# Two-layer graph attention over 1354 nodes with MLP and layer norms

A Trainium2 kernel in raw Bass, and a series of changes to it. Each change is traced through the code, then its result is given.

The kernel runs five phases in order (`prep`, `layer0`, `between`, `layer1`, `tail`), each in its own `nc.Block()` with its own semaphores, and the engines meet at a barrier where a block ends. `prep` transposes weights and features, encodes the adjacency, scatters ones into `edge_dram` and projects queries and keys. `layer0` and `layer1` loop over 11 tiles of 128 nodes and 8 heads: the vector engine masks scores and takes maxima, the scalar engine applies `Exp`, and the tensor engine computes scores (in `layer0`), transposes probabilities and sums into `Y` or `O`. Inside a phase only semaphore counts order the engines; in the loops of these two phases each wait's count is computed from the tile index `t` and, where it applies, the head `h` or a running link number. `tail` applies the ELU, a four-layer MLP, the residual and the last layer norm.

## The inputs

The reference program's inputs, by name, type and shape:

~~~text
x: float32 [1354, 512]
adj: float32 [1354, 1354]
L0_gnn_rel_pair_index: int32 [10000, 2]
L0_gnn_Wq: float32 [512, 512]
L0_gnn_bq: float32 [512]
L0_gnn_Wk: float32 [512, 512]
L0_gnn_bk: float32 [512]
L1_gnn_W: float32 [8, 512, 64]
L1_gnn_a1: float32 [8, 64]
L1_gnn_a2: float32 [8, 64]
L1_gnn_W1: float32 [256, 512]
L1_gnn_b1: float32 [256]
L1_gnn_W2: float32 [128, 256]
L1_gnn_b2: float32 [128]
L1_gnn_W3: float32 [256, 128]
L1_gnn_b3: float32 [256]
L1_gnn_W4: float32 [512, 256]
L1_gnn_b4: float32 [512]
~~~

## The kernel

This version passes the check below.

~~~python
from contextlib import ExitStack
import concourse.bass as bass
from concourse import mybir
ALU = mybir.AluOpType
ACT = mybir.ActivationFunctionType
F32 = mybir.dt.float32
BF16 = mybir.dt.bfloat16
I32 = mybir.dt.int32
U32 = mybir.dt.uint32
AX_X = mybir.AxisListType.X
P = 128
N = 1354
NT = (N + P - 1) // P
NFULL = N // P
LAST = N - NFULL * P
NP = NT * P
D = 512
FT = D // P
HEADS = 8
DK = D // HEADS
EDGES = 10000
EROWS = 125
ECOLS = EDGES // EROWS
CH = [(c, min(512, N - c)) for c in range(0, N, 512)]
TG = [(t, min(4, NT - t)) for t in range(0, NT, 4)]
BIG = 3.0e38
NEG = 9.0e15
EPS = 1.0e-5
def width(t):
    return LAST if t == NT - 1 else P
def program(nc, x, adj, rel, Wq, bq, Wk, bk, W, a1, a2, W1, b1, W2, b2, W3, b3, W4, b4, out, edge_dram, dvec_dram):
    with ExitStack() as ctx:
        def sb(name, shape, dt=F32):
            return ctx.enter_context(nc.sbuf_tensor(name, shape, dt))
        code = sb("code", [P, NT, NP], BF16)
        nodes = sb("nodes", [P, NT, D])
        featT = sb("featT", [P, FT, NP])
        x1 = sb("x1", [P, NT, D])
        qk = sb("qk", [P, 2, FT, NP])
        wcat = sb("wcat", [P, FT, D])
        va = sb("va", [P, FT, 2 * HEADS])
        w1T = sb("w1T", [P, FT, 2 * P])
        w2T = sb("w2T", [P, 2, P])
        w3T = sb("w3T", [P, 2 * P])
        w4T = sb("w4T", [P, 2, D])
        b4bc = sb("b4bc", [P, D])
        bias = sb("bias", [P, 16])
        ident = sb("ident", [P, P])
        stat = sb("stat", [P, 4, NT])
        esd = sb("esd", [P, NT, 2 * HEADS])
        small = sb("small", [P, 64])
        work = sb("work", [P, 8800])
        erow = small[:, 0:1]
        wh = nodes
        hT1 = featT[:, :, :].rearrange("p f n -> p (f n)")[:, 0:NT * D].rearrange("p (t d) -> p t d", t=NT)
        dbc = qk[:, :, :, :].rearrange("p a f n -> p (a f n)")[:, 0:HEADS * N].rearrange("p (h n) -> p h n", h=HEADS)
        def sem(stack, name):
            return stack.enter_context(nc.semaphore(name))
        prep(nc, sem, locals())
        layer0(nc, sem, locals())
        between(nc, sem, locals())
        layer1(nc, sem, locals())
        tail(nc, sem, locals())
def prep(nc, sem, v):
    x, adj, rel, out = v["x"], v["adj"], v["rel"], v["out"]
    code, nodes, featT, x1, qk, wcat, va = (v[k] for k in ("code", "nodes", "featT", "x1", "qk", "wcat", "va"))
    bias, ident, work, b4bc = v["bias"], v["ident"], v["work"], v["b4bc"]
    edge_dram = v["edge_dram"]
    x1f = x1[:, :, :].rearrange("p t d -> p (t d)")
    qnat = work[:, 0:2048].rearrange("p (t f) -> p t f", t=FT)
    knat = work[:, 2048:4096].rearrange("p (t f) -> p t f", t=FT)
    qTw = work[:, 4096:6144].rearrange("p (t o) -> p t o", t=FT)
    kTw = work[:, 6144:8192].rearrange("p (t o) -> p t o", t=FT)
    adjt = [x1f[:, 0:N], x1f[:, 1408:1408 + N]]
    w1n = x1f[:, 2816:3840].rearrange("p (t f) -> p t f", t=2)
    w2n = x1f[:, 3840:4096]
    w3n = x1f[:, 4096:4352].rearrange("p (t f) -> p t f", t=2)
    w4n = x1f[:, 4352:5376].rearrange("p (t f) -> p t f", t=4)
    w1T, w2T, w3T, w4T = v["w1T"], v["w2T"], v["w3T"], v["w4T"]
    with ExitStack() as ctx:
        def S(name):
            return sem(ctx, name)
        qkf = qk[:, :, :, :].rearrange("p a f n -> p (a f n)")
        zeros = qkf[:, 0:N]
        abc = qkf[:, 2048:3072].rearrange("p (k d) -> p k d", k=2)
        prod = qkf[:, 3072:3584]
        brow = ctx.enter_context(nc.sbuf_tensor("brow", [13, P], F32))
        pair = ctx.enter_context(nc.sbuf_tensor("pair", [EROWS, 2 * ECOLS], I32))
        ef = ctx.enter_context(nc.sbuf_tensor("ef", [EROWS, 4, ECOLS], F32))
        eidx = ctx.enter_context(nc.sbuf_tensor("eidx", [EROWS, ECOLS], I32))
        onesc = ctx.enter_context(nc.sbuf_tensor("onesc", [EROWS, 1], F32))
        TP = ctx.enter_context(nc.psum_tensor("TP", [P, 4, 512], F32))
        QP = ctx.enter_context(nc.psum_tensor("QP", [P, 2, 512], F32))
        x_in, wqk_in, wcat_in, a_in, mlp_in, bias_in, rel_in = (S(n) for n in (
            "x_in", "wqk_in", "wcat_in", "a_in", "mlp_in", "bias_in", "rel_in"))
        adj_in = [S("adj_in0"), S("adj_in1")]
        padded, zero_done, ident_set, ident_done = S("padded"), S("zero_done"), S("ident_set"), S("ident_done")
        zeroed, scattered, index_done = S("zeroed"), S("scattered"), S("index_done")
        tp_full, tp_used, qp_full, qp_used = S("tp_full"), S("tp_used"), S("qp_full"), S("qp_used")
        code_done, dve_chain, va_done = S("code_done"), S("dve_chain"), S("va_done")
        jobs = []
        for src, dst in ((qnat, qTw), (knat, kTw)):
            for f in range(FT):
                jobs.append(("wqk", [src[:, t, f * P:(f + 1) * P] for t in range(FT)], dst[:, f, :]))
        for f in range(FT):
            for t0, k in TG:
                jobs.append(("x", [nodes[:, t, f * P:(f + 1) * P] for t in range(t0, t0 + k)],
                             featT[:, f, t0 * P:(t0 + k) * P]))
        for f in range(FT):
            jobs.append(("mlp", [w1n[:, t, f * P:(f + 1) * P] for t in range(2)], w1T[:, f, :]))
        for f in range(2):
            jobs.append(("mlp", [w2n[:, f * P:(f + 1) * P]], w2T[:, f, :]))
        jobs.append(("mlp", [w3n[:, t, :] for t in range(2)], w3T[:, :]))
        for f in range(2):
            jobs.append(("mlp", [w4n[:, t, f * P:(f + 1) * P] for t in range(4)], w4T[:, f, :]))
        jobs.append(("bias", [brow[:, :]], bias[:, 0:13]))
        qkjobs = [(a, o, c, w) for a in range(2) for o in range(FT) for c, w in ((0, 512), (512, 512), (1024, 384))]
        block = ctx.enter_context(nc.Block())
        @block.sync
        def _(sp):
            sp.dma_start(qnat, v["Wq"].rearrange("(t p) f -> p t f", p=P)).then_inc(wqk_in, 16)
            sp.dma_start(knat, v["Wk"].rearrange("(t p) f -> p t f", p=P)).then_inc(wqk_in, 16)
            sp.wait_ge(padded, 1)
            sp.dma_start(nodes[:, 0:NFULL, :], x[0:NFULL * P, :].rearrange("(t p) f -> p t f", p=P)).then_inc(x_in, 16)
            sp.dma_start(nodes[0:LAST, NFULL, :], x[NFULL * P:N, :]).then_inc(x_in, 16)
            for name, c, k in (("bq", 0, 4), ("bk", 4, 4), ("b1", 8, 2), ("b2", 10, 1), ("b3", 11, 2)):
                sp.dma_start(brow[c:c + k, :], v[name].rearrange("(t p) -> t p", p=P)).then_inc(bias_in, 16)
            for t in range(FT):
                sp.dma_start(wcat[:, t, :].rearrange("p (h d) -> p h d", h=HEADS),
                             v["W"][:, t * P:(t + 1) * P, :].rearrange("h p d -> p h d")).then_inc(wcat_in, 16)
            for t in range(NT):
                if t >= 2:
                    sp.wait_ge(code_done, t - 1)
                sp.dma_start(adjt[t % 2][0:width(t), :], adj[t * P:t * P + width(t), :]).then_inc(adj_in[t % 2], 16)
        @block.scalar
        def _(act):
            act.dma_start(pair[:, :], rel.rearrange("(p c) k -> p (c k)", p=EROWS)).then_inc(rel_in, 16)
            act.dma_start(w1n, v["W1"].rearrange("(t p) f -> p t f", p=P)).then_inc(mlp_in, 16)
            act.dma_start(w2n, v["W2"]).then_inc(mlp_in, 16)
            act.dma_start(w3n, v["W3"].rearrange("(t p) f -> p t f", p=P)).then_inc(mlp_in, 16)
            act.dma_start(w4n, v["W4"].rearrange("(t p) f -> p t f", p=P)).then_inc(mlp_in, 16)
            act.dma_start(b4bc[:, :], v["b4"].rearrange("(a d) -> a d", a=1).to_broadcast([P, D])
                          ).then_inc(mlp_in, 16)
            for k, name in enumerate(("a1", "a2")):
                act.dma_start(abc[:, k, :], v[name].rearrange("(a h) d -> a (h d)", a=1).to_broadcast([P, D])
                              ).then_inc(a_in, 16)
            act.wait_ge(zero_done, 1)
            for t in range(NT):
                act.dma_start(edge_dram[t * P:(t + 1) * P, :], zeros).then_inc(zeroed, 16)
            for n, (_, blocks, dst) in enumerate(jobs):
                act.wait_ge(tp_full, n + 1)
                nc.scalar.copy(dst, TP[:, n % 4, 0:dst.shape[-1]]).then_inc(tp_used, 1)
            act.wait_ge(tp_used, len(jobs))
            act.wait_ge(va_done, 1)
            act.wait_ge(zeroed, 16 * NT)
            for n, (a, o, c, w) in enumerate(qkjobs):
                act.wait_ge(qp_full, n + 1)
                nc.scalar.activation(qk[:, a, o, c:c + w], QP[:, n % 2, 0:w], ACT.Identity,
                                     bias=bias[:, 4 * a + o:4 * a + o + 1]).then_inc(qp_used, 1)
            act.wait_ge(mlp_in, 80)
        @block.gpsimd
        def _(pool):
            nc.gpsimd.memset(ident[:, :], 0.0).then_inc(ident_set, 1)
            pool.wait_ge(ident_set, 1)
            nc.gpsimd.affine_select(out=ident[:, :], in_=ident[:, :], compare_op=ALU.not_equal, fill=1.0, base=0,
                                    pattern=[[-1, P]], channel_multiplier=1).then_inc(ident_done, 1)
            pool.wait_ge(zeroed, 16 * NT)
            pool.wait_ge(index_done, 1)
            for c in range(ECOLS):
                pool.wait_ge(scattered, 16 * c)
                nc.gpsimd.indirect_dma_start(
                    out=edge_dram.rearrange("a (b k) -> (a b) k", k=1),
                    out_offset=bass.IndirectOffsetOnAxis(ap=eidx[:, c:c + 1].bitcast(U32), axis=0),
                    in_=onesc[:, 0:1], in_offset=None, bounds_check=N * N - 1, oob_is_err=False).then_inc(scattered, 16)
            pool.wait_ge(scattered, 16 * ECOLS)
        @block.vector
        def _(dve):
            links = [0]
            def link(ins):
                links[0] += 1
                ins.then_inc(dve_chain, 1)
                dve.wait_ge(dve_chain, links[0])
            nc.vector.memset(zeros, 0.0).then_inc(zero_done, 1)
            nc.vector.memset(nodes[64:P, NFULL, :], 0.0).then_inc(padded, 1)
            link(nc.vector.memset(code[:, :, :], 0.0))
            nc.vector.memset(onesc[:, :], 1.0)
            dve.wait_ge(rel_in, 16)
            both = pair[:, :].rearrange("p (c k) -> p k c", k=2)
            for k in range(2):
                link(nc.vector.tensor_copy(ef[:, k, :], both[:, k, :]))
                link(nc.vector.tensor_scalar(ef[:, 2, :], ef[:, k, :], 0.0, float(N), ALU.is_lt, ALU.mult))
                link(nc.vector.tensor_tensor(ef[:, k, :], ef[:, k, :], ef[:, 2, :], ALU.add))
            link(nc.vector.tensor_tensor(ef[:, 2, :], ef[:, 0, :], ef[:, 1, :], ALU.not_equal))
            for k in range(2):
                for lim, op in ((0.0, ALU.is_ge), (float(N), ALU.is_lt)):
                    link(nc.vector.scalar_tensor_tensor(ef[:, 2, :], ef[:, k, :], lim, ef[:, 2, :], op, ALU.mult))
            link(nc.vector.scalar_tensor_tensor(ef[:, 3, :], ef[:, 0, :], float(N), ef[:, 1, :], ALU.mult, ALU.add))
            link(nc.vector.scalar_tensor_tensor(ef[:, 3, :], ef[:, 3, :], float(-N * N), ef[:, 2, :], ALU.add, ALU.mult))
            link(nc.vector.tensor_scalar(ef[:, 3, :], ef[:, 3, :], float(N * N), None, ALU.add))
            nc.vector.tensor_copy(eidx[:, :], ef[:, 3, :]).then_inc(index_done, 1)
            dve.wait_ge(wcat_in, 64)
            dve.wait_ge(a_in, 32)
            for k in range(2):
                for t in range(FT):
                    link(nc.vector.tensor_tensor(prod, wcat[:, t, :], abc[:, k, :], ALU.mult))
                    link(nc.vector.tensor_reduce(va[:, t, k * HEADS:(k + 1) * HEADS],
                                                 prod.rearrange("p (h d) -> p h d", h=HEADS), AX_X, ALU.add))
            dve.sem_inc(va_done, 1)
            for t in range(NT):
                w = width(t)
                dve.wait_ge(adj_in[t % 2], 16 * (t // 2 + 1))
                link(nc.vector.tensor_scalar(code[0:w, t, 0:N], adjt[t % 2][0:w, :], 1.0, None, ALU.is_equal))
                nc.vector.scalar_tensor_tensor(code[0:w, t, 0:N], adjt[t % 2][0:w, :], 0.0, code[0:w, t, 0:N],
                                               ALU.is_gt, ALU.add).then_inc(code_done, 1)
        @block.tensor
        def _(pe):
            pe.wait_ge(ident_done, 1)
            waits = {"wqk": (wqk_in, 32), "x": (x_in, 32), "mlp": (mlp_in, 80), "bias": (bias_in, 80)}
            for n, (kind, blocks, dst) in enumerate(jobs):
                pe.wait_ge(*waits[kind])
                if n >= 4:
                    pe.wait_ge(tp_used, n - 3)
                for k, b in enumerate(blocks):
                    r = b.shape[0]
                    last = nc.tensor.transpose(TP[:, n % 4, k * P:k * P + r], b, ident[0:r, 0:r])
                last.then_inc(tp_full, 1)
            pe.wait_ge(tp_used, len(jobs))
            for n, (a, o, c, w) in enumerate(qkjobs):
                if n >= 2:
                    pe.wait_ge(qp_used, n - 1)
                wT = (qTw, kTw)[a]
                for f in range(FT):
                    last = nc.tensor.matmul(QP[:, n % 2, 0:w], wT[:, f, o * P:(o + 1) * P], featT[:, f, c:c + w],
                                            start=(f == 0), stop=(f == FT - 1))
                last.then_inc(qp_full, 1)
def layer0(nc, sem, v):
    code, nodes, x1, qk, stat, ident, work, small = (v[k] for k in (
        "code", "nodes", "x1", "qk", "stat", "ident", "work", "small"))
    edge_dram = v["edge_dram"]
    o = 0
    def cut(w):
        nonlocal o
        o += w
        return work[:, o - w:o]
    T = [cut(N), cut(N)]
    mask = cut(NP)
    acc = cut(NP)
    edge = cut(N)
    qs = cut(FT * P).rearrange("p (f n) -> p f n", f=FT)
    factT = cut(NP)
    with ExitStack() as ctx:
        def S(name):
            return sem(ctx, "l0_" + name)
        SP_ = [ctx.enter_context(nc.psum_tensor(f"S{k}", [P, 3, 512], F32)) for k in range(2)]
        Y = ctx.enter_context(nc.psum_tensor("Y", [P, D], F32))
        Sf = [s[:, :, :].rearrange("p b n -> p (b n)") for s in SP_]
        edge_in, q_staged, scores, masked, top, prob, accd, transposed, copied, summed, done, mask_ready, chain = (
            S(n) for n in ("edge_in", "q_staged", "scores", "masked", "top", "prob", "accd", "transposed", "copied",
                           "summed", "done", "mask_ready", "chain"))
        nmax, den, rden = small[:, 0:8], small[:, 8:16], small[:, 16:24]
        block = ctx.enter_context(nc.Block())
        @block.sync
        def _(sp):
            with sp.Fori(0, NT) as t:
                sp.wait_ge(done, t)
                sp.dma_start(edge, edge_dram[bass.ts(t, P), :]).then_inc(edge_in, 16)
        @block.scalar
        def _(act):
            with act.Fori(0, NT) as t:
                act.wait_ge(summed, t)
                nc.scalar.activation(qs, qk[:, 0, :, bass.ts(t, P)], ACT.Copy, scale=DK ** -0.5).then_inc(q_staged, 1)
                for h in range(HEADS):
                    act.wait_ge(top, t * HEADS + (h + 1))
                    nc.scalar.activation(T[h % 2], T[h % 2], ACT.Exp, bias=nmax[:, h:h + 1],
                                         accum_out=den[:, h:h + 1]).then_inc(prob, 1)
                act.wait_ge(transposed, t + 1)
                nc.scalar.copy(factT, Sf[0][:, 0:NP]).then_inc(copied, 1)
        @block.tensor
        def _(pe):
            with pe.Fori(0, NT) as t:
                pe.wait_ge(q_staged, t + 1)
                pe.wait_ge(copied, t)
                for h in range(HEADS):
                    if h >= 2:
                        pe.wait_ge(masked, t * HEADS + (h - 1))
                    r = DK * (h % 2)
                    for c, w in CH:
                        last = nc.tensor.matmul(Sf[h % 2][:, c:c + w], qs[r:r + DK, h // 2, :],
                                                qk[r:r + DK, 1, h // 2, c:c + w], start=True, stop=True)
                    last.then_inc(scores, 1)
                pe.wait_ge(accd, t + 1)
                for k in range(NT):
                    last = nc.tensor.transpose(Sf[0][:, k * P:(k + 1) * P], acc[:, k * P:(k + 1) * P], ident[:, :])
                last.then_inc(transposed, 1)
                pe.wait_ge(copied, t + 1)
                pe.wait_ge(done, t)
                for k in range(NT):
                    last = nc.tensor.matmul(Y[:, :], factT[:, k * P:(k + 1) * P], nodes[:, k, :],
                                            start=(k == 0), stop=(k == NT - 1))
                last.then_inc(summed, 1)
        @block.vector
        def _(dve):
            LINKS = 3 + 3 * HEADS - 1
            nc.vector.memset(acc[:, N:NP], 0.0)
            with dve.Fori(0, NT) as t:
                links = [0]
                def link(ins):
                    links[0] += 1
                    ins.then_inc(chain, 1)
                    dve.wait_ge(chain, t * LINKS + links[0])
                link(nc.vector.tensor_scalar(mask, code[:, t, :], 1.5, -BIG, ALU.is_lt, ALU.mult))
                dg = mask[:, bass.ts(t, P)]
                link(nc.vector.scalar_tensor_tensor(dg, ident[:, :], 1.0, dg, ALU.not_equal, ALU.mult))
                link(nc.vector.scalar_tensor_tensor(dg, ident[:, :], 1.0e-7, dg, ALU.mult, ALU.add))
                dve.wait_ge(edge_in, (t + 1) * 16)
                for h in range(HEADS + 1):
                    if h < HEADS:
                        dve.wait_ge(scores, t * HEADS + (h + 1))
                        nc.vector.tensor_tensor(T[h % 2], Sf[h % 2][:, 0:N], edge, ALU.mult).then_inc(masked, 1)
                        dve.wait_ge(masked, t * HEADS + (h + 1))
                        link(nc.vector.tensor_tensor(T[h % 2], T[h % 2], mask[:, 0:N], ALU.add))
                        nc.vector.tensor_reduce(nmax[:, h:h + 1], T[h % 2], AX_X, ALU.max, negate=True).then_inc(top, 1)
                    if h >= 1:
                        g = h - 1
                        dve.wait_ge(prob, t * HEADS + h)
                        link(nc.vector.reciprocal(rden[:, g:g + 1], den[:, g:g + 1]))
                        if g == 0:
                            link(nc.vector.tensor_scalar(acc[:, 0:N], T[0], rden[:, 0:1], None, ALU.mult))
                        elif g < HEADS - 1:
                            link(nc.vector.scalar_tensor_tensor(acc[:, 0:N], T[g % 2], rden[:, g:g + 1], acc[:, 0:N],
                                                                ALU.mult, ALU.add))
                        else:
                            nc.vector.scalar_tensor_tensor(acc[:, 0:N], T[g % 2], rden[:, g:g + 1], acc[:, 0:N],
                                                           ALU.mult, ALU.add).then_inc(accd, 1)
                dve.wait_ge(summed, t + 1)
                nc.vector.scalar_tensor_tensor(x1[:, t, :], Y[:, :], 1.0 / HEADS, nodes[:, t, :],
                                               ALU.mult, ALU.add).then_inc(done, 1)
                assert links[0] == LINKS
def between(nc, sem, v):
    x1, featT, nodes, wcat, va, stat, esd, ident, work, small = (v[k] for k in (
        "x1", "featT", "nodes", "wcat", "va", "stat", "esd", "ident", "work", "small"))
    dbc, wh, dvec_dram = v["dbc"], v["wh"], v["dvec_dram"]
    with ExitStack() as ctx:
        def S(name):
            return sem(ctx, "b_" + name)
        TP = ctx.enter_context(nc.psum_tensor("TPb", [P, 2, 512], F32))
        WP = ctx.enter_context(nc.psum_tensor("WP", [P, 2, 512], F32))
        EP = ctx.enter_context(nc.psum_tensor("EP", [P, 2, 512], F32))
        dvec = work[0:HEADS, 0:N]
        stats = ctx.enter_context(nc.sbuf_tensor("stats0", [P, NT, 6], F32))
        (var_ready, dev_ready, normed, tp_full, tp_used, wh_full, wh_used, e_full, e_used, vec_out, vec_in, chain) = (
            S(n) for n in ("var_ready", "dev_ready", "normed", "tp_full", "tp_used", "wh_full", "wh_used", "e_full",
                           "e_used", "vec_out", "vec_in", "chain"))
        tjobs = [(t0, k, f) for t0, k in TG for f in range(FT)]
        block = ctx.enter_context(nc.Block())
        @block.scalar
        def _(act):
            act.wait_ge(var_ready, 1)
            nc.scalar.activation(stat[:, 2, :], stat[:, 1, :], ACT.Sqrt).then_inc(dev_ready, 1)
            for n, (t0, k, f) in enumerate(tjobs):
                act.wait_ge(tp_full, n + 1)
                nc.scalar.copy(featT[:, f, t0 * P:(t0 + k) * P], TP[:, n % 2, 0:k * P]).then_inc(tp_used, 1)
            for n, (c, w) in enumerate(CH):
                act.wait_ge(e_full, n + 1)
                nc.scalar.copy(dvec[:, c:c + w], EP[0:HEADS, n % 2, 0:w]).then_inc(e_used, 1)
            act.wait_ge(e_used, len(CH))
            act.dma_start(dvec_dram, dvec).then_inc(vec_out, 16)
            act.wait_ge(vec_out, 16)
            for h in range(HEADS):
                act.dma_start(dbc[:, h, :], dvec_dram[h:h + 1, :].to_broadcast([P, N])).then_inc(vec_in, 16)
            act.wait_ge(vec_in, 16 * HEADS)
        @block.vector
        def _(dve):
            links = [0]
            def link(ins):
                links[0] += 1
                ins.then_inc(chain, 1)
                dve.wait_ge(chain, links[0])
            for t in range(NT):
                link(nc.vector.bn_stats(stats[:, t, :], x1[:, t, :]))
                link(nc.vector.bn_aggr(stat[:, 0:2, t], stats[:, t, :]))
            layer_norm_scale(nc, dve, link, stat, var_ready, dev_ready, small[:, 0:NT])
            for t in range(NT):
                nc.vector.tensor_scalar(x1[:, t, :], x1[:, t, :], stat[:, 0, t:t + 1], stat[:, 3, t:t + 1],
                                        ALU.subtract, ALU.mult).then_inc(normed, 1)
            for t in range(NT):
                dve.wait_ge(wh_full, t + 1)
                nc.vector.tensor_copy(wh[:, t, :], WP[:, t % 2, :])
                nc.vector.tensor_copy(esd[:, t, :], EP[:, t % 2, 0:2 * HEADS]).then_inc(wh_used, 1)
        @block.tensor
        def _(pe):
            for n, (t0, k, f) in enumerate(tjobs):
                pe.wait_ge(normed, t0 + k)
                if n >= 2:
                    pe.wait_ge(tp_used, n - 1)
                for j in range(k):
                    last = nc.tensor.transpose(TP[:, n % 2, j * P:(j + 1) * P], x1[:, t0 + j, f * P:(f + 1) * P],
                                               ident[:, :])
                last.then_inc(tp_full, 1)
            pe.wait_ge(tp_used, len(tjobs))
            for t in range(NT):
                if t >= 2:
                    pe.wait_ge(wh_used, t - 1)
                for f in range(FT):
                    nc.tensor.matmul(WP[:, t % 2, :], featT[:, f, t * P:(t + 1) * P], wcat[:, f, :],
                                     start=(f == 0), stop=(f == FT - 1))
                for f in range(FT):
                    last = nc.tensor.matmul(EP[:, t % 2, 0:2 * HEADS], featT[:, f, t * P:(t + 1) * P], va[:, f, :],
                                            start=(f == 0), stop=(f == FT - 1))
                last.then_inc(wh_full, 1)
            pe.wait_ge(wh_used, NT)
            for n, (c, w) in enumerate(CH):
                if n >= 2:
                    pe.wait_ge(e_used, n - 1)
                for f in range(FT):
                    last = nc.tensor.matmul(EP[0:HEADS, n % 2, 0:w], va[:, f, HEADS:2 * HEADS], featT[:, f, c:c + w],
                                            start=(f == 0), stop=(f == FT - 1))
                last.then_inc(e_full, 1)
def layer_norm_scale(nc, dve, link, stat, var_ready, dev_ready, tmp):
    nc.vector.tensor_scalar(stat[:, 1, :], stat[:, 1, :], EPS, None, ALU.add).then_inc(var_ready, 1)
    dve.wait_ge(dev_ready, 1)
    link(nc.vector.reciprocal(stat[:, 3, :], stat[:, 2, :]))
    link(nc.vector.tensor_tensor(tmp, stat[:, 3, :], stat[:, 3, :], ALU.mult))
    link(nc.vector.tensor_tensor(tmp, tmp, stat[:, 1, :], ALU.mult))
    link(nc.vector.tensor_scalar(tmp, tmp, -0.5, 1.5, ALU.mult, ALU.add))
    link(nc.vector.tensor_tensor(stat[:, 3, :], stat[:, 3, :], tmp, ALU.mult))
def layer1(nc, sem, v):
    code, nodes, work, small, esd, ident = (v[k] for k in ("code", "nodes", "work", "small", "esd", "ident"))
    dbc, wh, hT1 = v["dbc"], v["wh"], v["hT1"]
    o = 0
    def cut(w):
        nonlocal o
        o += w
        return work[:, o - w:o]
    T = [cut(NP), cut(NP)]
    mask = cut(N)
    scaled = cut(N)
    PT = cut(NP)
    with ExitStack() as ctx:
        def S(name):
            return sem(ctx, "l1_" + name)
        SP_ = [ctx.enter_context(nc.psum_tensor(f"PT{k}", [P, 3, 512], F32)) for k in range(2)]
        O = ctx.enter_context(nc.psum_tensor("O", [P, D], F32))
        Sf = [s[:, :, :].rearrange("p b n -> p (b n)") for s in SP_]
        top, prob, transposed, copied, mixed, done, chain = (
            S(n) for n in ("top", "prob", "transposed", "copied", "mixed", "done", "chain"))
        nmax, den, rden = small[:, 0:8], small[:, 8:16], small[:, 16:24]
        block = ctx.enter_context(nc.Block())
        @block.scalar
        def _(act):
            with act.Fori(0, NT) as t:
                for h in range(HEADS + 1):
                    if h < HEADS:
                        act.wait_ge(top, t * HEADS + (h + 1))
                        nc.scalar.activation(T[h % 2][:, 0:N], T[h % 2][:, 0:N], ACT.Exp, bias=nmax[:, h:h + 1],
                                             accum_out=den[:, h:h + 1]).then_inc(prob, 1)
                    if h >= 1:
                        act.wait_ge(transposed, t * HEADS + h)
                        act.wait_ge(mixed, t * HEADS + (h - 1))
                        nc.scalar.copy(PT, Sf[(h - 1) % 2][:, 0:NP]).then_inc(copied, 1)
        @block.tensor
        def _(pe):
            with pe.Fori(0, NT) as t:
                for h in range(HEADS):
                    pe.wait_ge(prob, t * HEADS + (h + 1))
                    for k in range(NT):
                        last = nc.tensor.transpose(Sf[h % 2][:, k * P:(k + 1) * P], T[h % 2][:, k * P:(k + 1) * P],
                                                   ident[:, :])
                    last.then_inc(transposed, 1)
                    pe.wait_ge(copied, t * HEADS + (h + 1))
                    if h == 0:
                        pe.wait_ge(done, t)
                    for k in range(NT):
                        last = nc.tensor.matmul(O[:, h * DK:(h + 1) * DK], PT[:, k * P:(k + 1) * P],
                                                wh[:, k, h * DK:(h + 1) * DK], start=(k == 0), stop=(k == NT - 1))
                    last.then_inc(mixed, 1)
        @block.vector
        def _(dve):
            LINKS = 1 + 3 * HEADS + 1
            nc.vector.memset(T[0][:, N:NP], 0.0)
            nc.vector.memset(T[1][:, N:NP], 0.0)
            with dve.Fori(0, NT) as t:
                links = [0]
                def link(ins):
                    links[0] += 1
                    ins.then_inc(chain, 1)
                    dve.wait_ge(chain, t * LINKS + links[0])
                link(nc.vector.tensor_scalar(mask, code[:, t, 0:N], 1.0e38, -NEG, ALU.mult, ALU.add))
                for h in range(HEADS):
                    link(nc.vector.tensor_scalar(scaled, dbc[:, h, :], esd[:, t, h:h + 1], 0.2, ALU.add, ALU.mult))
                    if h >= 2:
                        dve.wait_ge(transposed, t * HEADS + (h - 1))
                    else:
                        dve.wait_ge(done, t)
                        dve.wait_ge(transposed, t * HEADS)
                    Th = T[h % 2][:, 0:N]
                    link(nc.vector.scalar_tensor_tensor(Th, dbc[:, h, :], esd[:, t, h:h + 1], scaled, ALU.add, ALU.max))
                    link(nc.vector.tensor_tensor(Th, Th, mask, ALU.min))
                    nc.vector.tensor_reduce(nmax[:, h:h + 1], Th, AX_X, ALU.max, negate=True).then_inc(top, 1)
                dve.wait_ge(mixed, (t + 1) * HEADS)
                link(nc.vector.reciprocal(rden, den))
                nc.vector.tensor_tensor(hT1[:, t, :].rearrange("p (h d) -> p h d", h=HEADS),
                                        O[:, :].rearrange("p (h d) -> p h d", h=HEADS),
                                        rden.rearrange("p (h d) -> p h d", d=1).to_broadcast([P, HEADS, DK]),
                                        ALU.mult).then_inc(done, 1)
                assert links[0] == LINKS
def tail(nc, sem, v):
    x1, hT1, stat, ident, work, small, bias, b4bc = (v[k] for k in (
        "x1", "hT1", "stat", "ident", "work", "small", "bias", "b4bc"))
    w1T, w2T, w3T, w4T, out = (v[k] for k in ("w1T", "w2T", "w3T", "w4T", "out"))
    nodes = v["nodes"]
    qkf = v["qk"][:, :, :, :].rearrange("p a f n -> p (a f n)")
    encT = [qkf[:, k * 2048:(k + 1) * 2048].rearrange("p (f n) -> p f n", f=FT) for k in range(2)]
    o1 = [work[:, k * 1024:(k + 1) * 1024].rearrange("p (f n) -> p f n", f=2) for k in range(2)]
    o2 = [work[:, 2048 + k * 512:2560 + k * 512] for k in range(2)]
    o3 = [work[:, 3072 + k * 1024:4096 + k * 1024].rearrange("p (f n) -> p f n", f=2) for k in range(2)]
    ex = [work[:, 5120 + k * 512:5632 + k * 512] for k in range(2)]
    with ExitStack() as ctx:
        def S(name):
            return sem(ctx, "t_" + name)
        TP = ctx.enter_context(nc.psum_tensor("TPt", [P, 2, 512], F32))
        MP = ctx.enter_context(nc.psum_tensor("MP", [P, 2, 512], F32))
        OP = ctx.enter_context(nc.psum_tensor("OP", [P, 2, 512], F32))
        stats = ctx.enter_context(nc.sbuf_tensor("stats1", [P, NT, 6], F32))
        (neg_ready, exp_ready, elu_done, tp_full, tp_used, mm_full, mm_used, out_full, out_used, var_ready, dev_ready,
         normed, stored, chain) = (S(n) for n in (
            "neg_ready", "exp_ready", "elu_done", "tp_full", "tp_used", "mm_full", "mm_used", "out_full", "out_used",
            "var_ready", "dev_ready", "normed", "stored", "chain"))
        NG = len(TG)
        block = ctx.enter_context(nc.Block())
        @block.sync
        def _(sp):
            for g, (t0, k) in enumerate(TG):
                sp.wait_ge(normed, t0 + k)
                full = min(k, NFULL - t0)
                sp.dma_start(out[t0 * P:(t0 + full) * P, :].rearrange("(t p) f -> p t f", p=P),
                             x1[:, t0:t0 + full, :]).then_inc(stored, 16)
            sp.dma_start(out[NFULL * P:N, :], x1[0:LAST, NFULL, :]).then_inc(stored, 16)
            sp.wait_ge(stored, 16 * (NG + 1))
        @block.scalar
        def _(act):
            for t in range(NT):
                act.wait_ge(neg_ready, t + 1)
                nc.scalar.activation(ex[t % 2], ex[t % 2], ACT.Exp).then_inc(exp_ready, 1)
            m = 0
            for g, (t0, k) in enumerate(TG):
                w = k * P
                for f in range(FT):
                    act.wait_ge(tp_full, g * FT + f + 1)
                    nc.scalar.copy(encT[g % 2][:, f, 0:w], TP[:, f % 2, 0:w]).then_inc(tp_used, 1)
                for dst, b in ((o1[g % 2][:, 0, 0:w], 8), (o1[g % 2][:, 1, 0:w], 9), (o2[g % 2][:, 0:w], 10),
                               (o3[g % 2][:, 0, 0:w], 11), (o3[g % 2][:, 1, 0:w], 12)):
                    act.wait_ge(mm_full, m + 1)
                    nc.scalar.activation(dst, MP[:, m % 2, 0:w], ACT.Relu, bias=bias[:, b:b + 1]).then_inc(mm_used, 1)
                    m += 1
            act.wait_ge(var_ready, 1)
            nc.scalar.activation(stat[:, 2, :], stat[:, 1, :], ACT.Sqrt).then_inc(dev_ready, 1)
        @block.tensor
        def _(pe):
            m = 0
            for g, (t0, k) in enumerate(TG):
                w = k * P
                pe.wait_ge(elu_done, t0 + k)
                for f in range(FT):
                    if g * FT + f >= 2:
                        pe.wait_ge(tp_used, g * FT + f - 1)
                    for j in range(k):
                        last = nc.tensor.transpose(TP[:, f % 2, j * P:(j + 1) * P], hT1[:, t0 + j, f * P:(f + 1) * P],
                                                   ident[:, :])
                    last.then_inc(tp_full, 1)
                pe.wait_ge(tp_used, (g + 1) * FT)
                e, a, b, c = encT[g % 2], o1[g % 2], o2[g % 2], o3[g % 2]
                layers = ([[(w1T[:, f, o * P:(o + 1) * P], e[:, f, 0:w]) for f in range(FT)] for o in range(2)],
                          [[(w2T[:, f, :], a[:, f, 0:w]) for f in range(2)]],
                          [[(w3T[:, o * P:(o + 1) * P], b[:, 0:w])] for o in range(2)])
                for layer in layers:
                    pe.wait_ge(mm_used, m)
                    for terms in layer:
                        for n, (l, r) in enumerate(terms):
                            last = nc.tensor.matmul(MP[:, m % 2, 0:w], l, r, start=(n == 0), stop=(n == len(terms) - 1))
                        last.then_inc(mm_full, 1)
                        m += 1
                pe.wait_ge(mm_used, m)
                for j in range(k):
                    t = t0 + j
                    if t >= 2:
                        pe.wait_ge(out_used, t - 1)
                    for f in range(2):
                        last = nc.tensor.matmul(OP[:, t % 2, :], c[:, f, j * P:(j + 1) * P], w4T[:, f, :],
                                                start=(f == 0), stop=(f == 1))
                    last.then_inc(out_full, 1)
        @block.vector
        def _(dve):
            links = [0]
            def link(ins):
                links[0] += 1
                ins.then_inc(chain, 1)
                dve.wait_ge(chain, links[0])
            for t in range(NT):
                link(nc.vector.tensor_tensor(x1[:, t, :], x1[:, t, :], b4bc[:, :], ALU.add))
            for t in range(NT + 1):
                if t < NT:
                    nc.vector.tensor_scalar(ex[t % 2], hT1[:, t, :], 0.0, None, ALU.min).then_inc(neg_ready, 1)
                if t >= 1:
                    z = hT1[:, t - 1, :]
                    dve.wait_ge(exp_ready, t)
                    link(nc.vector.tensor_scalar(ex[(t - 1) % 2], ex[(t - 1) % 2], -1.0, None, ALU.add))
                    nc.vector.scalar_tensor_tensor(z, z, 0.0, ex[(t - 1) % 2], ALU.max, ALU.add).then_inc(elu_done, 1)
                    dve.wait_ge(elu_done, t)
            for t in range(NT):
                dve.wait_ge(out_full, t + 1)
                nc.vector.tensor_tensor(x1[:, t, :], OP[:, t % 2, :], x1[:, t, :], ALU.add).then_inc(out_used, 1)
                dve.wait_ge(out_used, t + 1)
                link(nc.vector.bn_stats(stats[:, t, :], x1[:, t, :]))
                link(nc.vector.bn_aggr(stat[:, 0:2, t], stats[:, t, :]))
            layer_norm_scale(nc, dve, link, stat, var_ready, dev_ready, small[:, 0:NT])
            for t in range(NT):
                nc.vector.tensor_scalar(x1[:, t, :], x1[:, t, :], stat[:, 0, t:t + 1], stat[:, 3, t:t + 1],
                                        ALU.subtract, ALU.mult).then_inc(normed, 1)
_INS = ['x', 'adj', 'L0_gnn_rel_pair_index', 'L0_gnn_Wq', 'L0_gnn_bq', 'L0_gnn_Wk', 'L0_gnn_bk', 'L1_gnn_W',
        'L1_gnn_a1', 'L1_gnn_a2', 'L1_gnn_W1', 'L1_gnn_b1', 'L1_gnn_W2', 'L1_gnn_b2', 'L1_gnn_W3', 'L1_gnn_b3',
        'L1_gnn_W4', 'L1_gnn_b4']
def kernel(**inputs):
    import numpy as np
    import concourse.bacc as bacc
    from concourse.bass_utils import run_bass_kernel_spmd
    nc = bacc.Bacc("TRN2", target_bir_lowering=False, num_devices=1)
    arrays, args = {}, []
    for name in _INS:
        a = np.ascontiguousarray(inputs[name])
        arrays[f"in_{name}"] = a
        args.append(nc.dram_tensor(f"in_{name}", a.shape, mybir.dt.from_np(a.dtype), kind="ExternalInput").ap())
    args.append(nc.dram_tensor("out_0", (N, D), F32, kind="ExternalOutput").ap())
    args.append(nc.dram_tensor("edge_matrix", (NP, N), F32, kind="Internal").ap())
    args.append(nc.dram_tensor("dst_scores", (HEADS, N), F32, kind="Internal").ap())
    program(nc, *args)
    r = run_bass_kernel_spmd(nc, [arrays], core_ids=[0])
    return r.results[0]["out_0"]
~~~

## The check

Each version is built for the chip and then run in the instruction-level simulator with its race detector on. The run must end, and the outputs must be finite and agree with the reference within bounds. A version can fail by a data race (a PSUM bank conflict among them), a semaphore race, a deadlock, NaN or inf, wrong values, a read of memory that it has not written, or a refusal by the build. The simulator fills memory that was never written with NaN and refuses most reads of bytes that still belong to an earlier tile.

## Change 1, to the kernel above

~~~diff
--- before.py
+++ after.py
@@ -302,6 +302,7 @@
         def _(dve):
             LINKS = 3 + 3 * HEADS - 1
             nc.vector.memset(acc[:, N:NP], 0.0)
+            dve.sem_inc(done, 1)
             with dve.Fori(0, NT) as t:
                 links = [0]
                 def link(ins):
~~~

The change adds one increment of `done` by the vector engine ahead of `layer0`'s tile loop and leaves every wait on `done` at its old count. Two things are to be checked: whether the sync engine's load of `edge` for a tile starts only after the previous tile's multiplies have read `edge`, and whether the matmuls into `Y` start only after the previous tile's `Y` has been read.

The sync engine's loop holds one wait, `sp.wait_ge(done, t)`, ahead of the load into `edge`, a single slice of `work`. `done` rises by 1 with the last vector instruction of each tile, and now also by `dve.sem_inc(done, 1)` before the loop. Tile 0 asks for 0. Tile 1 asks for 1, which the extra increment supplies before tile 0 has finished. The second load is then issued behind the first without waiting for it, since only the vector engine waits on `edge_in`. Both loads write all of `edge`. The Trainium skill (DMA: Bandwidth & Descriptors) states that sharing a queue does not order two DMAs' writes; a wait on the first one's semaphore does.

The matmuls into `Y` of tile 1 stand behind `pe.wait_ge(done, t)`, which the extra increment also meets. They still need `pe.wait_ge(accd, t + 1)`, raised behind `dve.wait_ge(edge_in, (t + 1) * 16)`, that is `edge_in` at 32. So the second load is issued before them, and the two unordered writes of `edge` are the race met first.

Verdict: it fails with a data race.

Result: the version failed with a data race.

~~~text
RaceCondition: Single-core race (core 0)
WRITE(work) without proper synchronization with prior op WRITE(work) that updates l0_edge_in to 16, but this WRITE only waited on l0_edge_in >= 0. Both are SDMA packets (numbered per (queue, engine) ring, over the whole run, in the order their producers registered them): prior is packets on HWDGE queue of SP (qSPDynamicHW) engines 0,1,2,3,4,5,6,7,8,9,10,11,12,13,14,15 (#24 on engine 0); current is packets on HWDGE queue of SP (qSPDynamicHW) engines 0,1,2,3,4,5,6,7,8,9,10,11,12,13,14,15 (#25 on engine 0): same ring (engine 0), but no packet from #24 up to (not including) #25 carries DMB or WB,  [cut]
[cut]
~~~

## Change 2, to the kernel above

~~~diff
--- before.py
+++ after.py
@@ -262,12 +262,13 @@
         @block.sync
         def _(sp):
             with sp.Fori(0, NT) as t:
-                sp.wait_ge(done, t)
+                sp.wait_ge(done, t + 1)
                 sp.dma_start(edge, edge_dram[bass.ts(t, P), :]).then_inc(edge_in, 16)
         @block.scalar
         def _(act):
+            act.sem_inc(copied, 1)
             with act.Fori(0, NT) as t:
-                act.wait_ge(summed, t)
+                act.wait_ge(summed, t + 1)
                 nc.scalar.activation(qs, qk[:, 0, :, bass.ts(t, P)], ACT.Copy, scale=DK ** -0.5).then_inc(q_staged, 1)
                 for h in range(HEADS):
                     act.wait_ge(top, t * HEADS + (h + 1))
@@ -277,9 +278,10 @@
                 nc.scalar.copy(factT, Sf[0][:, 0:NP]).then_inc(copied, 1)
         @block.tensor
         def _(pe):
+            pe.sem_inc(summed, 1)
             with pe.Fori(0, NT) as t:
                 pe.wait_ge(q_staged, t + 1)
-                pe.wait_ge(copied, t)
+                pe.wait_ge(copied, t + 1)
                 for h in range(HEADS):
                     if h >= 2:
                         pe.wait_ge(masked, t * HEADS + (h - 1))
@@ -292,8 +294,8 @@
                 for k in range(NT):
                     last = nc.tensor.transpose(Sf[0][:, k * P:(k + 1) * P], acc[:, k * P:(k + 1) * P], ident[:, :])
                 last.then_inc(transposed, 1)
-                pe.wait_ge(copied, t + 1)
-                pe.wait_ge(done, t)
+                pe.wait_ge(copied, t + 2)
+                pe.wait_ge(done, t + 1)
                 for k in range(NT):
                     last = nc.tensor.matmul(Y[:, :], factT[:, k * P:(k + 1) * P], nodes[:, k, :],
                                             start=(k == 0), stop=(k == NT - 1))
@@ -302,6 +304,7 @@
         def _(dve):
             LINKS = 3 + 3 * HEADS - 1
             nc.vector.memset(acc[:, N:NP], 0.0)
+            dve.sem_inc(done, 1)
             with dve.Fori(0, NT) as t:
                 links = [0]
                 def link(ins):
@@ -332,7 +335,7 @@
                         else:
                             nc.vector.scalar_tensor_tensor(acc[:, 0:N], T[g % 2], rden[:, g:g + 1], acc[:, 0:N],
                                                            ALU.mult, ALU.add).then_inc(accd, 1)
-                dve.wait_ge(summed, t + 1)
+                dve.wait_ge(summed, t + 2)
                 nc.vector.scalar_tensor_tensor(x1[:, t, :], Y[:, :], 1.0 / HEADS, nodes[:, t, :],
                                                ALU.mult, ALU.add).then_inc(done, 1)
                 assert links[0] == LINKS
@@ -455,11 +458,13 @@
                         nc.scalar.activation(T[h % 2][:, 0:N], T[h % 2][:, 0:N], ACT.Exp, bias=nmax[:, h:h + 1],
                                              accum_out=den[:, h:h + 1]).then_inc(prob, 1)
                     if h >= 1:
-                        act.wait_ge(transposed, t * HEADS + h)
-                        act.wait_ge(mixed, t * HEADS + (h - 1))
+                        act.wait_ge(transposed, t * HEADS + (h + 1))
+                        act.wait_ge(mixed, t * HEADS + h)
                         nc.scalar.copy(PT, Sf[(h - 1) % 2][:, 0:NP]).then_inc(copied, 1)
         @block.tensor
         def _(pe):
+            pe.sem_inc(transposed, 1)
+            pe.sem_inc(mixed, 1)
             with pe.Fori(0, NT) as t:
                 for h in range(HEADS):
                     pe.wait_ge(prob, t * HEADS + (h + 1))
@@ -479,6 +484,7 @@
             LINKS = 1 + 3 * HEADS + 1
             nc.vector.memset(T[0][:, N:NP], 0.0)
             nc.vector.memset(T[1][:, N:NP], 0.0)
+            dve.sem_inc(done, 1)
             with dve.Fori(0, NT) as t:
                 links = [0]
                 def link(ins):
@@ -489,15 +495,15 @@
                 for h in range(HEADS):
                     link(nc.vector.tensor_scalar(scaled, dbc[:, h, :], esd[:, t, h:h + 1], 0.2, ALU.add, ALU.mult))
                     if h >= 2:
-                        dve.wait_ge(transposed, t * HEADS + (h - 1))
+                        dve.wait_ge(transposed, t * HEADS + h)
                     else:
-                        dve.wait_ge(done, t)
-                        dve.wait_ge(transposed, t * HEADS)
+                        dve.wait_ge(done, t + 1)
+                        dve.wait_ge(transposed, t * HEADS + 1)
                     Th = T[h % 2][:, 0:N]
                     link(nc.vector.scalar_tensor_tensor(Th, dbc[:, h, :], esd[:, t, h:h + 1], scaled, ALU.add, ALU.max))
                     link(nc.vector.tensor_tensor(Th, Th, mask, ALU.min))
                     nc.vector.tensor_reduce(nmax[:, h:h + 1], Th, AX_X, ALU.max, negate=True).then_inc(top, 1)
-                dve.wait_ge(mixed, (t + 1) * HEADS)
+                dve.wait_ge(mixed, t * HEADS + (HEADS + 1))
                 link(nc.vector.reciprocal(rden, den))
                 nc.vector.tensor_tensor(hT1[:, t, :].rearrange("p (h d) -> p h d", h=HEADS),
                                         O[:, :].rearrange("p (h d) -> p h d", h=HEADS),
~~~

The change raises `copied`, `summed` and `done` in `layer0` and `transposed`, `mixed` and `done` in `layer1` once before the loops, and adds one to most waits on them. Two things are to be checked: whether each rewritten wait still names the same event as before, and whether `layer1`'s matmuls into `O`, behind `pe.wait_ge(done, t)`, follow the previous tile's read of `O`.

In `layer0`, only the scalar engine raises `copied`, only the tensor engine `summed` and only the vector engine `done`. Each starts the loop at 1 and gains 1 per tile. All their waits gained 1: `done` twice at `t + 1`, `copied` at `t + 1` and `t + 2`, `summed` at `t + 1` and `t + 2`. In `layer1`, `transposed` and `mixed` start at 1 and gain 8 per tile, and their five waits gained 1, the last being `t * HEADS + (HEADS + 1)`. The vector engine's wait on `done` also gained 1. Each rewritten wait names its old event.

`pe.wait_ge(done, t)` kept its count, so in tile 1 the first increment alone meets it. Head 0's matmuls into `O` also stand behind `pe.wait_ge(prob, t * HEADS + (h + 1))`. That `prob` comes from an `Exp` that awaited `top`, and that `top` from a reduction placed after `dve.wait_ge(done, t + 1)`. Count `t + 1` is 1 plus `t` completed reads of `O`, so the previous tile's read has finished before the matmuls start.

Verdict: it passes the check.

Result: the version passed the check.

## Change 3, to the kernel above

~~~diff
--- before.py
+++ after.py
@@ -167,7 +167,6 @@
             pool.wait_ge(zeroed, 16 * NT)
             pool.wait_ge(index_done, 1)
             for c in range(ECOLS):
-                pool.wait_ge(scattered, 16 * c)
                 nc.gpsimd.indirect_dma_start(
                     out=edge_dram.rearrange("a (b k) -> (a b) k", k=1),
                     out_offset=bass.IndirectOffsetOnAxis(ap=eidx[:, c:c + 1].bitcast(U32), axis=0),
~~~

The change removes the wait on `scattered` before each indirect DMA in `prep`, so the scatters of all columns are issued without waiting for one another. Two things are to be checked: whether the final `pool.wait_ge(scattered, 16 * ECOLS)` holds until every scatter has landed, and whether no two scatters that may write the same bytes of `edge_dram` need an order between them.

Each of the 80 scatters adds 16 to `scattered`, and `pool.wait_ge(scattered, 16 * ECOLS)` asks for 1280. That total needs every increment of every scatter, so the final wait still holds until all have landed.

Each scatter names as its destination the whole of `edge_dram`, through `edge_dram.rearrange("a (b k) -> (a b) k", k=1)`, and picks elements by a column of `eidx`. The indices come from `rel`, and no line makes them distinct between columns. Any two scatters may therefore write the same bytes. The only line that ordered them was the wait for `16 * c`; `zeroed` and `index_done` are awaited once, before the loop. The Pool queue now issues scatter after scatter with earlier ones in flight. The Trainium skill (DMA: Bandwidth & Descriptors) states that nothing orders DMAs across the 16 engines, and that an author's order is the completion semaphore.

Two writes of `edge_dram` thus run unordered, a data race. Every source element is 1.0, so a repeated index would store the same value in either order; what is broken is the order the check demands.

Verdict: it fails with a data race.

Result: the version failed with a data race.

~~~text
RaceCondition: Single-core race (core 0)
WRITE(edge_matrix) without proper synchronization with prior op WRITE(edge_matrix) that updates scattered to 80, but this WRITE only waited on scattered >= 0. Both are SDMA packets (numbered per (queue, engine) ring, over the whole run, in the order their producers registered them): prior is packet #4 on SWDGE queue 0 (qPoolDynamic) engine 6; current is packet #20 on SWDGE queue 0 (qPoolDynamic) engine 5: different SDMA engines of one queue, and nothing but a waited semaphore orders packets across engines. Remedy: wait the earlier DMA's semaphore before issuing the later one, or keep every pac [cut]
[cut]
~~~

## Change 4, on top of change 2

~~~diff
--- before.py
+++ after.py
@@ -474,7 +474,7 @@
                     last.then_inc(transposed, 1)
                     pe.wait_ge(copied, t * HEADS + (h + 1))
                     if h == 0:
-                        pe.wait_ge(done, t)
+                        pe.wait_ge(done, t + 1)
                     for k in range(NT):
                         last = nc.tensor.matmul(O[:, h * DK:(h + 1) * DK], PT[:, k * P:(k + 1) * P],
                                                 wh[:, k, h * DK:(h + 1) * DK], start=(k == 0), stop=(k == NT - 1))
~~~

The change raises by one the count of `done` that the tensor engine in `layer1` awaits before each tile's first matmul into `O`. Two things are to be checked: whether `done` can reach `t + 1` in every tile without that tile's own matmuls, and whether the new count places the writes of `O` after the vector engine's read of the previous tile's `O`.

`done` in `layer1` has two sources, both on the vector engine: `dve.sem_inc(done, 1)` after the two memsets, with no wait ahead of it, and the closing `tensor_tensor` into `hT1` of each tile. Its value is 1 plus the number of finished tiles. Tile 0 asks the tensor engine for 1, which the first increment gives. Tile `t` asks for `t + 1`, which needs the `t` earlier tiles. The last of those waits for `mixed` at 1 + 8t, reached by matmuls that the tensor engine issued before entering tile `t`. The count never depends on the tile's own matmuls.

`O` is one buffer of 512 fp32 columns, and its only reader is that closing `tensor_tensor`, which carries `.then_inc(done, 1)`. Count `t + 1` therefore arrives when the read of the previous tile's `O` completes. The wait stands at `h == 0`, ahead of that tile's first matmul into `O`, and heads 1 to 7 follow it in the same instruction stream. Every write of `O` in a tile comes after the earlier read.

Verdict: it passes the check.

Result: the version passed the check.

## Change 5, on top of change 4

~~~diff
--- before.py
+++ after.py
@@ -484,7 +484,6 @@
             LINKS = 1 + 3 * HEADS + 1
             nc.vector.memset(T[0][:, N:NP], 0.0)
             nc.vector.memset(T[1][:, N:NP], 0.0)
-            dve.sem_inc(done, 1)
             with dve.Fori(0, NT) as t:
                 links = [0]
                 def link(ins):
~~~

The change removes the vector engine's increment of `done` ahead of `layer1`'s tile loop and leaves the waits on `done` at `t + 1`. Two things are to be checked: whether the tensor engine's `pe.wait_ge(done, t + 1)` names a count reached before the matmuls into `O` it guards, and whether the vector engine's `dve.wait_ge(done, t + 1)` can be met in the first tile.

`done` in `layer1` is now raised only by the closing `tensor_tensor` into `hT1`, so it is 0 in tile 0. The tensor engine's `pe.wait_ge(done, t + 1)` asks there for 1. That `tensor_tensor` stands behind `dve.wait_ge(mixed, t * HEADS + (HEADS + 1))`, which asks for 9: the 1 raised before the loop plus 8 matmul groups. The first group stands behind the wait on `done`, so this count cannot be reached before the matmuls it guards.

The vector engine meets its own wait sooner. In tile 0, head 0, it computes `scaled` and then executes `dve.wait_ge(done, t + 1)`, asking for 1. The increment that would give 1 is further down the same instruction stream, so the engine stops there. No reduction raises `top`, and the scalar engine stays at `top` ≥ 1. No `Exp` raises `prob`, and the tensor engine stays at `prob` ≥ 1, ahead of its wait on `done`. The vector engine's wait thus closes the first circle, and nothing in the loop can move again.

Verdict: it deadlocks.

Result: the version deadlocked.

~~~text
DeadlockException: Deadlock detected!
simulate(): machine quiescent with 29 timeline(s) still parked — deadlock:
  core 0 I-1696: parked on DeviceAcquire { device: Engine { engine: Activation, component: WAIT_STAGE }, role: OTHER, parts: DeviceParts { mask: 65535, mode: 0 } }
  core 0 I-1696: parked on SemWait { wait: SyncWait { sync_type: semaphore, id: 148, ant_name: Some("l1_top"), wait_mode: sem_ge_reg, wait_value: None, wait_reg: Some("Activation_tmp_1693") }, receive_overhead_ns: 8 }
  core 0 I-1698: parked on DeviceAcquire { device: Engine { engine: Activation, component: WAIT_STAGE }, role: OTHER, parts: DeviceParts { mask: 65535, mode: 0 } }
  core 0 I-1767: parked on DeviceAcquire { device: Engine { engine: PE, component: WAIT_STAGE }, role: OTHER, parts: DeviceParts { mask: 65535, mode: 0 } }
[cut]
~~~

## Change 6, on top of change 4

~~~diff
--- before.py
+++ after.py
@@ -266,9 +266,8 @@
                 sp.dma_start(edge, edge_dram[bass.ts(t, P), :]).then_inc(edge_in, 16)
         @block.scalar
         def _(act):
-            act.sem_inc(copied, 1)
             with act.Fori(0, NT) as t:
-                act.wait_ge(summed, t + 1)
+                act.wait_ge(summed, t)
                 nc.scalar.activation(qs, qk[:, 0, :, bass.ts(t, P)], ACT.Copy, scale=DK ** -0.5).then_inc(q_staged, 1)
                 for h in range(HEADS):
                     act.wait_ge(top, t * HEADS + (h + 1))
~~~

The change removes the scalar engine's increment of `copied` ahead of `layer0`'s loop and lowers its wait on `summed` from `t + 1` to `t`. Two things are to be checked: whether the tensor engine's `pe.wait_ge(copied, t + 1)` can be met in the first tile, and whether `qs` is rewritten only after the previous tile's score matmuls have read it.

`copied` in `layer0` is now raised only by `nc.scalar.copy(factT, Sf[0][:, 0:NP])` at the end of each tile. In tile 0 the tensor engine passes `q_staged` ≥ 1 and then executes `pe.wait_ge(copied, t + 1)`, asking for 1 while `copied` is 0. The score matmuls stand behind that wait, so `scores` stays 0. The vector engine stops at `scores` ≥ 1 and raises no `top`. The scalar engine has staged `qs` and stops at `top` ≥ 1, well ahead of its copy into `factT`. The copy needs `top`, `top` needs `scores`, `scores` needs `copied`: the circle closes in the first tile.

`qs` is rewritten in tile `t` after `act.wait_ge(summed, t)`. With `summed` starting at 1, tile 1 would pass on that first increment. By then, however, the scalar engine has already waited for `top` at 8t, and each `top` is raised after the vector engine awaited the same count of `scores`. All eight score groups of the previous tile have finished, so this place holds. The deadlock comes from `copied` alone.

Verdict: it deadlocks.

Result: the version deadlocked.

~~~text
DeadlockException: Deadlock detected!
simulate(): machine quiescent with 33 timeline(s) still parked — deadlock:
  core 0 I-1044: parked on DeviceAcquire { device: Engine { engine: PE, component: WAIT_STAGE }, role: OTHER, parts: DeviceParts { mask: 65535, mode: 0 } }
  core 0 I-1044: parked on SemWait { wait: SyncWait { sync_type: semaphore, id: 131, ant_name: Some("l0_copied"), wait_mode: sem_ge_reg, wait_value: None, wait_reg: Some("PE_tmp_1040") }, receive_overhead_ns: 29 }
  core 0 I-1045: parked on DeviceAcquire { device: Engine { engine: PE, component: WAIT_STAGE }, role: OTHER, parts: DeviceParts { mask: 65535, mode: 0 } }
  core 0 I-1046: parked on DeviceAcquire { device: Engine { engine: PE, component: WAIT_STAGE }, role: OTHER, parts: DeviceParts { mask: 65535, mode: 0 } }
[cut]
~~~

## Change 7, to the kernel above

~~~diff
--- before.py
+++ after.py
@@ -254,6 +254,7 @@
         SP_ = [ctx.enter_context(nc.psum_tensor(f"S{k}", [P, 3, 512], F32)) for k in range(2)]
         Y = ctx.enter_context(nc.psum_tensor("Y", [P, D], F32))
         Sf = [s[:, :, :].rearrange("p b n -> p (b n)") for s in SP_]
+        stats = ctx.enter_context(nc.sbuf_tensor("stats0", [P, 6], F32))
         edge_in, q_staged, scores, masked, top, prob, accd, transposed, copied, summed, done, mask_ready, chain = (
             S(n) for n in ("edge_in", "q_staged", "scores", "masked", "top", "prob", "accd", "transposed", "copied",
                            "summed", "done", "mask_ready", "chain"))
@@ -300,7 +301,7 @@
                 last.then_inc(summed, 1)
         @block.vector
         def _(dve):
-            LINKS = 3 + 3 * HEADS - 1
+            LINKS = 3 + 3 * HEADS - 1 + 2
             nc.vector.memset(acc[:, N:NP], 0.0)
             with dve.Fori(0, NT) as t:
                 links = [0]
@@ -333,8 +334,10 @@
                             nc.vector.scalar_tensor_tensor(acc[:, 0:N], T[g % 2], rden[:, g:g + 1], acc[:, 0:N],
                                                            ALU.mult, ALU.add).then_inc(accd, 1)
                 dve.wait_ge(summed, t + 1)
-                nc.vector.scalar_tensor_tensor(x1[:, t, :], Y[:, :], 1.0 / HEADS, nodes[:, t, :],
-                                               ALU.mult, ALU.add).then_inc(done, 1)
+                link(nc.vector.scalar_tensor_tensor(x1[:, t, :], Y[:, :], 1.0 / HEADS, nodes[:, t, :],
+                                                    ALU.mult, ALU.add))
+                link(nc.vector.bn_stats(stats[:, :], x1[:, t, :]))
+                nc.vector.bn_aggr(stat[:, 0:2, t], stats[:, :]).then_inc(done, 1)
                 assert links[0] == LINKS
 def between(nc, sem, v):
     x1, featT, nodes, wcat, va, stat, esd, ident, work, small = (v[k] for k in (
@@ -347,7 +350,6 @@
         WP = ctx.enter_context(nc.psum_tensor("WP", [P, 2, 512], F32))
         EP = ctx.enter_context(nc.psum_tensor("EP", [P, 2, 512], F32))
         dvec = work[0:HEADS, 0:N]
-        stats = ctx.enter_context(nc.sbuf_tensor("stats0", [P, NT, 6], F32))
         (var_ready, dev_ready, normed, tp_full, tp_used, wh_full, wh_used, e_full, e_used, vec_out, vec_in, chain) = (
             S(n) for n in ("var_ready", "dev_ready", "normed", "tp_full", "tp_used", "wh_full", "wh_used", "e_full",
                            "e_used", "vec_out", "vec_in", "chain"))
@@ -376,9 +378,6 @@
                 links[0] += 1
                 ins.then_inc(chain, 1)
                 dve.wait_ge(chain, links[0])
-            for t in range(NT):
-                link(nc.vector.bn_stats(stats[:, t, :], x1[:, t, :]))
-                link(nc.vector.bn_aggr(stat[:, 0:2, t], stats[:, t, :]))
             layer_norm_scale(nc, dve, link, stat, var_ready, dev_ready, small[:, 0:NT])
             for t in range(NT):
                 nc.vector.tensor_scalar(x1[:, t, :], x1[:, t, :], stat[:, 0, t:t + 1], stat[:, 3, t:t + 1],
~~~

The change moves `bn_stats` and `bn_aggr` from `between` into `layer0`'s tile loop, with a single-tile `stats` buffer and `done` now raised by `bn_aggr`. Two things are to be checked: whether each tile's `bn_stats` writes `stats` only after the previous tile's `bn_aggr` has read it, and whether `layer_norm_scale` in `between` reads `stat` only after the last `bn_aggr` has written it.

Within a tile the vector engine writes `x1[:, t, :]` under `link`, then `bn_stats` under `link`, so `bn_aggr` starts with `stats` complete. The linked count per tile is 26 + 2 = 28, as the new `LINKS` says. `bn_aggr` itself is not linked; it raises `done`. The sync engine's `sp.wait_ge(done, t)` for the next load of `edge` needs every earlier `bn_aggr` finished. The next tile's vector work passes `dve.wait_ge(edge_in, (t + 1) * 16)`, which needs that load. The path `bn_aggr`, `done`, load, `edge_in` thus puts each `bn_stats` after the previous tile's read of `stats`.

`bn_aggr` writes columns `stat[:, 0:2, t]` for all 11 tiles. `layer_norm_scale` first reads `stat[:, 1, :]` in `between`, whose block is opened after `layer0`'s block has ended with its barrier over the engines. The last `bn_aggr` belongs to the earlier block, so all 11 columns are written before that read. Rows 2 and 3 of `stat` are still filled by the `Sqrt` and the reciprocal before use.

Verdict: it passes the check.

Result: the version passed the check.
